# A change to a kernel

A Trainium2 kernel in raw Bass. Each change is traced through the code before it is run; then its result is given, and at the end why.

## The inputs

From the reference program:

~~~python
kernel_name = 'mk_gnn_ffn_d1_gnn_r32_7790d2'
~~~

The reference program's inputs, by name, type and shape:

~~~text
x: float32 [3125, 256]
src: int32 [50000]
dst: int32 [50000]
edge_attr_4: float32 [50000, 4]
edge_attr_8: float32 [50000, 8]
node_vec1: float32 [3125, 1]
L0_gnn_W_sc0: float32 [64, 64]
L0_gnn_W_sc1: float32 [64, 64]
L0_gnn_W_lin1_0: float32 [64, 64]
L0_gnn_W_lin1_1: float32 [64, 64]
L0_gnn_fc_w0: float32 [8, 64]
L0_gnn_fc_w1: float32 [64, 256]
L0_gnn_W_lin2_0: float32 [128, 64]
L0_gnn_W_lin2_1: float32 [128, 64]
L0_ffn_Wr: float32 [256, 8]
L0_ffn_W1s: float32 [256, 1024]
L0_ffn_b1s: float32 [1024]
L0_ffn_W2s: float32 [1024, 256]
L0_ffn_b2s: float32 [256]
L0_ffn_W1p: float32 [8, 256, 1024]
L0_ffn_b1p: float32 [8, 1024]
L0_ffn_W2p: float32 [8, 1024, 256]
L0_ffn_b2p: float32 [8, 256]
~~~

## The kernel

This version passes the check below. Parts that the changes do not touch are left out, as marked.

~~~python
from contextlib import ExitStack
import numpy as np
import concourse.bass as bass
from concourse import mybir
ALU = mybir.AluOpType
ACT = mybir.ActivationFunctionType
F32 = mybir.dt.float32
F32R = mybir.dt.float32r
I32 = mybir.dt.int32
AX_X = mybir.AxisListType.X
P = 128
NODES, FEAT, EDGES = 3125, 256, 50000
MUL, NB, RN, NUM_NEIGH = 64, 8, 64, 16.0
HID, EXPERTS = 1024, 8
EPS = 1e-5
NT = -(-NODES // P)
NPAD = NT * P
GROUP = 5
NG = NT // GROUP
C = 4
STEP = C * P
T = -(-EDGES // STEP)
EPAD = T * STEP
HALF = P // 2
SPAN = 64
BLOCKS = NPAD // SPAN
TOK = 256
SUB = TOK // P
# ... lines 29 to 42 stand in the diff
OUT_SCALE = C_X / float(np.sqrt(2 * MUL)) / float(np.sqrt(NUM_NEIGH)) / float(np.sqrt(RN))
INV_SQRT3 = 1.0 / float(np.sqrt(3.0))
def at(i, n=1):
    return bass.ds(i, n)
def gnn_moe_kernel(nc, x, src_t, dst_t, dst_w, sh_t, ele_t, z_t, w_sc0, w_sc1, w_l0, w_l1, fc0, fc1, w_20, w_21,
                   w_r, w1, b1, w2, b2, out):
    def dram(name, shape, dt=F32):
        return nc.dram_tensor(name, shape, dt, kind="Internal").ap()
# ... lines 51 to 59 stand in the diff
        ident = keep("ident", [P, P])
# ... lines 61 to 67 stand in the diff
        raw = keep("x_raw", [P, WW])
        whi0 = keep("x_whi0", [P, WW], F32R)
# ... lines 70 to 73 left out
        w_in, whi_done, wlo_done = (whole.enter_context(nc.semaphore(n)) for n in ("w_in", "whi_done", "wlo_done"))
        with ExitStack() as graph:
            def gkeep(name, shape, dt=F32):
                return graph.enter_context(nc.sbuf_tensor(name, shape, dt))
# ... lines 78 to 80 left out
            with ExitStack() as edges:
                def ekeep(name, shape, dt=F32):
                    return edges.enter_context(nc.sbuf_tensor(name, shape, dt))
# ... lines 84 to 96 left out
def chain_of(eng, sem):
    done = [0]
    def link(ins):
        done[0] += 1
        ins.then_inc(sem, 1)
        eng.wait_ge(sem, done[0])
# ... lines 103 to 106 left out
    ident, ones, earlier, iota_row = v["ident"], v["ones"], v["earlier"], v["iota_row"]
# ... lines 108 to 113 left out
        def sb(name, shape, dt=F32):
            return ctx.enter_context(nc.sbuf_tensor(name, shape, dt))
        def pb(name):
            return ctx.enter_context(nc.psum_tensor(name, [P, 512], F32))
        def sem(name):
            return ctx.enter_context(nc.semaphore(name))
# ... lines 120 to 150 left out
        z_in, w_in, dst_in, tab_in = sem("z_in"), sem("nw_in"), sem("dst_in"), sem("tab_in")
# ... lines 152 to 161 left out
        xn_ready, turned, xT_ready = sem("xn_ready"), sem("turned"), sem("xT_ready")
# ... lines 163 to 361 left out
def edge_block(nc, v):
    src_sb, dst_all, w0, fc_w = v["src_sb"], v["dst_all"], v["w0"], v["fc_w"]
    raw, w_in, iota_row = v["raw"], v["w_in"], v["iota_row"]
    first_node, rounds_i, y_sb = v["first_node"], v["rounds_i"], v["y_sb"]
    block_f, mask, residue = v["block_f"], v["mask"], v["residue"]
    h_tab, ele_t, sh_t, slots_d, out = v["h_tab"], v["ele_t"], v["sh_t"], v["slots_d"], v["out"]
    PART = STEP // 2
    RING = 7
# ... lines 370 to 373 left out
    with ExitStack() as ctx:
        def sb(name, shape, dt=F32):
            return ctx.enter_context(nc.sbuf_tensor(name, shape, dt))
        def pb(name):
            return ctx.enter_context(nc.psum_tensor(name, [P, 512], F32))
        def sem(name):
            return ctx.enter_context(nc.semaphore(name))
# ... lines 381 to 390 left out
        rows = [v["wlo0"][:, C * FEAT * i:C * FEAT * (i + 1)].bitcast(F32).rearrange("p (c a u) -> p c a u", c=C, a=4)
                for i in range(LENT)]
        rows += [sb(f"rows{i}", [P, C, 4, MUL])[:] for i in range(RING - LENT)]
# ... lines 394 to 405 stand in the diff
        row_in = [sem(f"row_in{i}") for i in range(RING)]
# ... lines 407 to 410 left out
        block = ctx.enter_context(nc.Block())
# ... lines 412 to 418 stand in the diff
                    for p in range(2):
# ... lines 420 to 424 left out
                                         ele_t[:, at(first_edge + PART * half, PART)]).then_inc(e_in[p], 16)
# ... lines 426 to 443 stand in the diff
                for t in range(T):
                    pool.wait_ge(prod_done, (r * T + t) * 2 + 2)
                    pool.sem_inc(gather_turn, 1)
                    for c in range(C):
                        pool.indirect_dma_start(
                            out=rows[t % RING][:, c, :, :].rearrange("p a u -> p (a u)"), out_offset=None, in_=h_tab,
                            in_offset=bass.IndirectOffsetOnAxis(ap=src_sb[:, t, c:c + 1], axis=0),
                        ).then_inc(row_in[t % RING], 16)
        @block.scalar
        def _(act):
            R = act.value_load(rounds_i[0:1, 0:1], min_val=1, max_val=BLOCKS + 1)
            def silu(r, j, p):
                act.wait_ge(hid_done, r * T + j + 1 + 2)
                act.wait_ge(w_done, r * T + j + 1)
                nc.scalar.activation(hid[p][:], psE[p][:, 0:PART], ACT.Silu,
                                     scale=1.0 / float(np.sqrt(NB))).then_inc(silu_done, 1)
# ... lines 460 to 600 left out
def update_block(nc, v):
    s_sb, y_sb, zo, ident, logits = v["s_sb"], v["y_sb"], v["zo"], v["ident"], v["logits"]
    xnew_d, xn_d, xT_d = v["xnew_d"], v["xn_d"], v["xT_d"]
    raw, whi0, wlo0, whi_done, wlo_done = v["raw"], v["whi0"], v["wlo0"], v["whi_done"], v["wlo_done"]
    WP = WW // (NG - 1)
    assert NG % 2 == 1 and WP * (NG - 1) == WW
    with ExitStack() as ctx:
        def sb(name, shape, dt=F32):
            return ctx.enter_context(nc.sbuf_tensor(name, shape, dt))
        def pb(name):
            return ctx.enter_context(nc.psum_tensor(name, [P, 512], F32))
        def sem(name):
            return ctx.enter_context(nc.semaphore(name))
        w2 = sb("u_w2", [P, 2, 2, P])
# ... lines 615 to 627 left out
        xhi = [v["cols_hi"], sb("u_xhi1", [P, KC, SH], F32R)]
        xlo = [v["cols_lo"], sb("u_xlo1", [P, KC, SH], F32R)]
        psY = [pb(f"u_psY{i}") for i in range(2)]
        psO = [pb(f"u_psO{i}") for i in range(2)]
        psX = [pb(f"u_psX{i}") for i in range(2)]
# ... lines 633 to 635 left out
        w_in, rows_out, cols_out = sem("u_w_in"), sem("u_rows_out"), sem("u_cols_out")
        w_ready, wzero, turned, yT_ready = sem("u_w_ready"), sem("u_wzero"), sem("u_turned"), sem("u_yT_ready")
# ... lines 638 to 647 left out
        def _(sp):
# ... lines 649 to 652 left out
            for part, half, side, cols, block_w in ((top, 0, 0, top, w_c), (bottom, 0, 0, bottom, w_c),
# ... lines 654 to 656 left out
                sp.dma_start(w2[part, half, side, cols], block_w).then_inc(w_in, 16)
            sp.dma_start(wr[:], v["w_r"].rearrange("(k p) e -> p k e", p=P)).then_inc(w_in, 16)
# ... lines 659 to 667 left out
                sp.sem_inc(x_ready, 1)
# ... lines 669 to 675 stand in the diff
            def store_cols(g, q, first_col):
                sp.wait_ge(lo_done, (g + 1) * GROUP + 2)
                for h, part in enumerate((xhi[q], xlo[q])):
                    sp.dma_start(xT_d[h, :, :, at(first_col, SH)], part[:].bitcast(F32)).then_inc(cols_out, 16)
# ... lines 680 to 690 left out
        def _(pool):
            pool.memset(w2[:], 0.0).then_inc(wzero, 1)
        @block.vector
        def _(dve):
            nc.vector.memset(eps[:], EPS)
            dve.wait_ge(w_in, 16 * 9)
# ... lines 697 to 707 left out
            def residual(g, j):
# ... lines 709 to 715 left out
                nc.vector.tensor_tensor(cols, cols, gnn[:, j, MUL:].rearrange("p (c u) -> p u c", c=3),
                                        ALU.add).then_inc(x_done, 1)
# ... lines 718 to 905 left out
def route_steps(nc, v, sb, dve, link, psR, psT):
    logits, pos_i, meta_i, counts_i = v["logits"], v["pos_i"], v["meta_i"], v["counts_i"]
    E = EXPERTS
    TALL = [P, NT, E]
# ... lines 910 to 922 left out
    slot = sb("r_slot", TALL)
    mine = sb("r_mine", TALL)
    need_i = sb("r_need_i", [P, E], I32)
    need = sb("r_need", [P, E])
# ... lines 927 to 933 stand in the diff
        return a.unsqueeze(2).to_broadcast(TALL)
# ... lines 935 to 978 left out
    def first_tiles():
        link(nc.vector.tensor_copy(ends[0][:], need[:]))
        at_, d = 0, 1
        while d < E:
            a, b = ends[at_], ends[1 - at_]
            nc.vector.tensor_copy(b[:, 0:d], a[:, 0:d])
# ... lines 985 to 990 stand in the diff
        link(nc.vector.tensor_tensor(slot[:], run[:], per_tile[:], ALU.subtract))
        link(nc.vector.tensor_tensor(slot[:], slot[:], rank[:], ALU.add))
        link(nc.vector.scalar_tensor_tensor(out=slot[:], in0=start[:].unsqueeze(1).to_broadcast(TALL),
                                            scalar=float(TOK), in1=slot[:], op0=ALU.mult, op1=ALU.add))
# ... lines 995 to 1008 stand in the diff
    with ExitStack() as ctx:
        def sb(name, shape, dt=F32):
            return ctx.enter_context(nc.sbuf_tensor(name, shape, dt))
# ... lines 1012 to 1021 stand in the diff
    return w[:, k * HID + P * f:k * HID + P * f + P]
# ... lines 1023 to 1027 left out
        ins = nc.tensor.matmul(ps, w1_part(w, k, f), x(k), start=(n == 0), stop=(n == len(terms) - 1))
    return ins
def down_product(nc, ps, hhi, hlo, whi, wlo, f):
    for n, (h, w) in enumerate(((hhi, whi), (hhi, wlo), (hlo, whi))):
        ins = nc.tensor.matmul(ps, h, w2_part(w, f), start=(f == 0 and n == 0), stop=(f == FC - 1 and n == 2))
    return ins
# ... lines 1034 to 1040 stand in the diff
        def pb(name):
            return ctx.enter_context(nc.psum_tensor(name, [P, 512], F32))
        def sem(name):
            return ctx.enter_context(nc.semaphore(name))
        xhi, xlo = v["cols_hi"], v["cols_lo"]
        xnew = sb("s_xnew", [P, GROUP, FEAT])
        hf = [sb(f"s_hf{i}", [P, SHH]) for i in range(4)]
        hhi = sb("s_hhi", [P, FC, SH], F32R)
# ... lines 1049 to 1056 stand in the diff
        shifted = sb("r_shifted", TALL)
        warm = sb("s_warm", [P, 2])
# ... lines 1059 to 1061 left out
        psB = [pb(f"s_psB{i}") for i in range(2)]
        psR, psT = pb("r_psR"), pb("r_psT")
# ... lines 1064 to 1072 stand in the diff
        r_consts, r_step, shift_done, exp_done = sem("r_consts"), sem("r_step"), sem("r_shift_done"), sem("r_exp_done")
        chosen_done, counted, placed = sem("r_chosen_done"), sem("r_counted"), sem("r_placed")
        router = dict(v, falling=falling, token_i=token_i, shifted=shifted, expd=expd, chosen=chosen,
                      shift_done=shift_done, exp_done=exp_done, chosen_done=chosen_done, counted=counted, placed=placed)
        block = ctx.enter_context(nc.Block())
        WP = WW // (NG - 1)
# ... lines 1079 to 1092 stand in the diff
            def store(tile):
                sp.dma_start(out[0:NPAD, :].rearrange("(t p) f -> p t f", p=P)[:, at(tile, GROUP), :], ob[:]
                             ).then_inc(o_out, 16)
            def load_columns(h, col):
                sp.wait_ge(up_done, (h + 1) * UP)
                for i, part in enumerate((xhi, xlo)):
                    sp.dma_start(part[:].bitcast(F32), xT_d[i, :, :, at(col, SH)]).then_inc(xT_in, 16)
# ... lines 1100 to 1107 stand in the diff
            store((NG - 1) * GROUP)
# ... lines 1109 to 1131 stand in the diff
        def _(pool):
# ... lines 1133 to 1163 stand in the diff
            nc.scalar.activation(warm[:, 0:1], v["ones"][:, 0:1], ACT.Exp)
            act.wait_ge(shift_done, 1)
            nc.scalar.activation(expd[:], shifted[:], ACT.Exp).then_inc(exp_done, 1)
            nc.scalar.activation(warm[:, 1:2], v["ones"][:, 0:1], ACT.Gelu)
            def hidden(g):
                def high(i):
                    f, half = i // 2, i % 2
                    act.wait_ge(gelu_done, g * UP + i + 1 + 4)
                    if i == 0:
                        act.wait_ge(down_done, g * GROUP + GROUP)
# ... lines 1174 to 1183 left out
            with act.Fori(0, NG - 1) as h:
                hidden(h)
                act.wait_ge(w_in, 64)
                part = at(h * WP, WP)
                nc.scalar.activation(whi[1][:, part], raw[:, part], ACT.Copy).then_inc(whi_part, 1)
            hidden(NG - 1)
            act.wait_ge(whi_part, NG - 1)
            act.sem_inc(whi_done, 1)
        @block.vector
        def _(dve):
# ... lines 1194 to 1196 left out
            def low(g, i):
# ... lines 1198 to 1200 left out
                nc.vector.tensor_tensor(hlo[:, f, cols], hf[i % 4][:], hhi[:, f, cols].bitcast(F32),
                                        ALU.subtract).then_inc(hlo_done, 1)
            def rows_ready(g):
# ... lines 1204 to 1206 left out
                dve.wait_ge(ob_free, g + 1)
            def output(g, j):
                t = g * GROUP + j
                dve.wait_ge(down_done, t + 1 + GROUP)
                nc.vector.tensor_tensor(biased[:, j % 2, :], psB[j % 2][:, 0:FEAT], b2_sb[:, 0, :], ALU.add
                                        ).then_inc(biased_done, 1)
                dve.wait_ge(biased_done, t + 1)
                nc.vector.tensor_tensor(ob[:, j, :], biased[:, j % 2, :], xnew[:, j, :], ALU.add
                                        ).then_inc(ob_done, 1)
# ... lines 1216 to 1264 left out
            dve.sem_inc(wlo_done, 1)
        @block.tensor
        def _(pe):
            pe.sem_inc(down_done, GROUP)
            def up(g, i):
                f, half = i // 2, i % 2
                pe.wait_ge(gelu_done, g * UP + i + 1)
                up_product(nc, psA[i % 4][:, 0:SHH], whi[0], wlo[0],
                           lambda k, half=half: xhi[:, k, SHH * half:SHH * half + SHH],
                           lambda k, half=half: xlo[:, k, SHH * half:SHH * half + SHH], f).then_inc(up_done, 1)
            def down(g, j):
                t = g * GROUP + j
                pe.wait_ge(ob_done, t + 1 if j == 0 else t)
# ... lines 1278 to 1282 left out
                ins.then_inc(down_done, 1)
            def count():
# ... lines 1285 to 1287 left out
                nc.tensor.matmul(psT[:, 0:NT * EXPERTS], v["ones"][:], flat, start=True, stop=True).then_inc(counted, 1)
# ... lines 1289 to 1293 left out
            with pe.Fori(0, NG - 1) as h:
                g = h + 1
                pe.wait_ge(xT_in, 32 * g)
                for i in range(UP):
# ... lines 1298 to 1306 stand in the diff
        def pb(name):
# ... lines 1308 to 1317 stand in the diff
        hhi = sb("q_hhi", [P, FC, TOK], F32R)
        hlo = sb("q_hlo", [P, FC, TOK], F32R)
        biased = sb("q_biased", [P, SUB, FEAT])
        ob = [sb(f"q_ob{m}", [P, FEAT]) for m in range(SUB)]
# ... lines 1322 to 1337 stand in the diff
            first = eng.value_load(counts_i[0:1, EXPERTS + e:EXPERTS + e + 1], min_val=LEAST * e, max_val=TILES - LEAST)
            return n, first
# ... lines 1340 to 1412 stand in the diff
        def _(dve):
# ... lines 1414 to 1433 stand in the diff
                nc.vector.tensor_copy(hhi[:, f, :], hf[f][:]).then_inc(hhi_done, 1)
            def low(s, f):
# ... lines 1436 to 1455 stand in the diff
                for f in range(FC):
# ... lines 1457 to 1478 stand in the diff
            output(first + n + 1, EXPERTS - 1)
# ... lines 1480 to 1486 stand in the diff
                        ins = nc.tensor.transpose(psX[:, TOK * k + P * m:TOK * k + P * m + P],
                                                  rows[:, m, P * k:P * k + P],
                                                  ident[:])
                ins.then_inc(turned, 1)
            def down(s, e, f, side):
                h = e % 2
                pe.wait_ge(hlo_done, s * FC + f + 1 + FC)
                if f == 0:
                    pe.wait_ge(ob_done, s * SUB + SUB)
# ... lines 1496 to 1501 left out
                if f == FC - 1:
                    ins.then_inc(down_done, 1)
            def tile(s, e, done=None):
                h = e % 2
                side = pe.snap(s % 2)
                if done is not None:
                    done_side = pe.snap(done[0] % 2)
                for f in range(FC):
                    if done is not None:
                        down(*done, f, done_side)
                    if f == 0:
                        pe.wait_ge(xlo_done, s + 2)
                    pe.wait_ge(gelu_done, s * FC + f + 1)
# ... lines 1515 to 1529 stand in the diff
            side = pe.snap(last % 2)
            for f in range(FC):
                down(last, EXPERTS - 1, f, side)
def kernel(**inputs):
# ... lines 1534 to 1536 left out
    def rows(m, n, mode="constant"):
        return np.pad(m, [(0, n - m.shape[0])] + [(0, 0)] * (m.ndim - 1), mode=mode)
    src = rows(a["src"], EPAD, "edge").reshape(T * C, P).T
    dst = rows(a["dst"], EPAD, "edge")
# ... lines 1541 to 1576 left out
~~~

## The check

Each version is built for the chip and then run in the instruction-level simulator with its race detector on. The run must end, and the outputs must be finite and agree with the reference within bounds. A version can fail by a data race, a semaphore race, a deadlock, NaN or inf, wrong values, a read of memory that it has not written, or a refusal by the build. The simulator fills memory that was never written with NaN and refuses most reads of bytes that still belong to an earlier tile. The race detector takes semaphore waits and drains, with what follows from them, as order. Queue order serves between TensorE's matmuls and transposes, except in the row-tile case below; on another engine it does not order a compute instruction's write after an earlier compute instruction's read, whatever the distance. It also counts as data races, when nothing orders them, two engines on one PSUM bank and 32-partition quadrant, reads included; two matmuls from different row tiles of one tiling mode into one bank and quadrant; and two Pool instructions in which different Q7 cores both read or both write the same 16 partitions, the cores being counted from each operand's start partition. A wait on an engine's compute instruction covers its earlier compute instructions. Most reads of SBUF or PSUM bytes last written under another tensor's name are refused, padding included.

## Change 1, to the kernel above

~~~diff
--- before.py
+++ after.py
@@ -29,14 +29,14 @@
 LEAST = 3
 TILES = 2 * NPAD // TOK + 2 + LEAST * (EXPERTS - 2)
 PIECES = 8
-SLOTS = T // 2 * TOK
-ROW = FEAT + 2
+PLACES = (TILES + 2) * SUB
+SLOTS = P * PLACES
 KC = FEAT // P
 FC = HID // P
 SH = GROUP * P
 SHH = SH // 2
 WW = KC * HID + FC * FEAT
-assert NG * GROUP == NT and T % 2 == 0 and T // 2 >= TILES + 1
+assert NG * GROUP == NT and T % 2 == 0
 C_S = float(np.float32(np.sin(np.pi / 8.0)))
 C_X = float(np.float32(np.cos(np.pi / 8.0)))
 INV_M = 1.0 / float(np.sqrt(MUL))
@@ -51,9 +51,9 @@
     h_tab = dram("h_tab", (NPAD, FEAT))
     span_d = dram("span_d", (T, 2))
     xnew_d = dram("xnew_d", (NPAD, FEAT))
-    xn_d = dram("xn_d", (NPAD, FEAT))
+    xn_d = dram("xn_d", (NPAD + P, FEAT))
     xT_d = dram("xT_d", (2, P, KC, NPAD - SH))
-    slots_d = dram("slots_d", (SLOTS, ROW))
+    slots_d = dram("slots_d", (SLOTS, 2), I32)
     with ExitStack() as whole:
         def keep(name, shape, dt=F32):
             return whole.enter_context(nc.sbuf_tensor(name, shape, dt))
@@ -61,7 +61,7 @@
         ones = keep("ones", [P, P])
         earlier = keep("earlier", [P, P])
         iota_row = keep("iota_row", [P, P])
-        counts_i = keep("counts_i", [1, 2 * EXPERTS], I32)
+        counts_i = keep("counts_i", [1, 2 * EXPERTS + 1], I32)
         pos_i = keep("pos_i", [P, NT, 2], I32)
         meta_i = keep("meta_i", [P, NT, 2, 2], I32)
         logits = keep("logits", [P, NT, EXPERTS])
@@ -394,12 +394,13 @@
         prod = [sb(f"prod{i}", [P, C, 8, MUL]) for i in range(2)]
         hot = [sb(f"hot{i}", [P, C, SPAN]) for i in range(2)]
         hots = [sb(f"hots{i}", [P, C, 4, SPAN]) for i in range(2)]
-        blank = sb("blank", [P, ROW])
+        blank = sb("blank", [P, FEAT])
+        empty = sb("empty", [P, PLACES, 2], I32)
         warm = sb("e_warm", [P, 1])
         psE = [pb(f"psE{i}") for i in range(2)]
         psW = [ctx.enter_context(nc.psum_tensor(f"psW{i}", [P, C, 4, MUL], F32)) for i in range(2)]
         psY = [pb(f"psY{i}") for i in range(2)]
-        z_out, all_blank = sem("z_out"), sem("all_blank")
+        z_out = sem("z_out")
         dve_step, pool_step, blank_set = sem("edve_step"), sem("epool_step"), sem("blank_set")
         e_in = [sem(f"ee_in{i}") for i in range(2)]
         sh_in = [sem(f"sh_in{i}") for i in range(2)]
@@ -412,7 +413,9 @@
         @block.sync
         def _(sp):
             sp.wait_ge(blank_set, 1)
-            sp.dma_start(out[NPAD:NPAD + P, :], blank[:, 0:FEAT]).then_inc(z_out, 16)
+            for dst in (out, v["xn_d"]):
+                sp.dma_start(dst[NPAD:NPAD + P, :], blank[:]).then_inc(z_out, 16)
+            sp.dma_start(slots_d.rearrange("(p n) c -> p n c", p=P), empty[:]).then_inc(z_out, 16)
             R = sp.value_load(rounds_i[0:1, 0:1], min_val=1, max_val=BLOCKS + 1)
             with sp.Fori(0, R) as r:
                 with sp.Fori(0, T // 2) as k:
@@ -426,18 +429,16 @@
                         first_sh = sp.snap(t * (4 * C))
                         sp.wait_ge(hots_done, r * T + t + 1)
                         sp.dma_start(sh_st[p][:], sh_t[:, at(first_sh, 4 * C)]).then_inc(sh_in[p], 16)
-                    first_slot = sp.snap(k * TOK)
-                    sp.dma_start(slots_d[at(first_slot, TOK), :].rearrange("(n p) f -> p n f", p=P),
-                                 blank[:].unsqueeze(1).to_broadcast([P, SUB, ROW])).then_inc(z_out, 16)
-            load_weights(sp, raw, v["w1"], v["w2"], 0, w_in)
-            sp.wait_ge(z_out, 16 + R * (16 * (T // 2)))
-            sp.sem_inc(all_blank, 1)
+            load_w1(sp, raw, v["w1"], 0, w_in)
+            load_w2(sp, raw, v["w2"], 0, w_in)
+            sp.wait_ge(z_out, 16 * 3)
             sp.wait_ge(w_in, 32)
         @block.gpsimd
         def _(pool):
             link = chain_of(pool, pool_step)
             link(pool.memset(blank[:], 0.0))
-            link(pool.iota(blank[:, FEAT:FEAT + 1].bitcast(I32), [[0, 1]], base=NPAD, channel_multiplier=1))
+            link(pool.memset(empty[:], 0))
+            link(pool.iota(empty[:, :, 0], [[0, PLACES]], base=NPAD, channel_multiplier=1))
             pool.sem_inc(blank_set, 1)
             R = pool.value_load(rounds_i[0:1, 0:1], min_val=1, max_val=BLOCKS + 1)
             with pool.Fori(0, R) as r:
@@ -669,7 +670,7 @@
             def store_rows(g, first):
                 sp.wait_ge(xn_done, (g + 1) * GROUP)
                 for src, dst in ((x_sb[:, at(first, GROUP), :], xnew_d), (xn[:], xn_d)):
-                    sp.dma_start(dst.rearrange("(t p) f -> p t f", p=P)[:, at(first, GROUP), :], src
+                    sp.dma_start(dst[0:NPAD, :].rearrange("(t p) f -> p t f", p=P)[:, at(first, GROUP), :], src
                                  ).then_inc(rows_out, 16)
                 sp.wait_ge(rows_out, 32 * (g + 1))
                 sp.sem_inc(rows_free, 1)
@@ -927,7 +928,10 @@
     need_f = sb("r_need_f", [P, E])
     ends = [sb(f"r_ends{k}", [P, E]) for k in range(2)]
     start = sb("r_start", [P, E])
-    pos = sb("r_pos", [P, NT])
+    pos = sb("r_pos", [P, NT, 2])
+    place_i = sb("r_place_i", [P, NT, 2], I32)
+    row_i = sb("r_row_i", [P, NT, 2], I32)
+    row = sb("r_row", [P, NT, 2])
     DOUBLINGS = (NT - 1).bit_length()
     run = running[DOUBLINGS % 2]
     def wide(a):
@@ -985,6 +989,8 @@
             link(nc.vector.tensor_tensor(b[:, d:], a[:, d:], a[:, 0:E - d], ALU.add))
             at_, d = 1 - at_, 2 * d
         link(nc.vector.tensor_tensor(start[:], ends[at_][:], need[:], ALU.subtract))
+        link(nc.vector.tensor_scalar(need_f[0:1, 0:1], ends[at_][0:1, E - 1:E], 2.0, None, ALU.subtract))
+        nc.vector.tensor_copy(counts_i[:, 2 * E:2 * E + 1], need_f[0:1, 0:1])
         nc.vector.tensor_copy(counts_i[:, 0:E], need[0:1, :])
         link(nc.vector.tensor_copy(counts_i[:, E:2 * E], start[0:1, :]))
     def slots():
@@ -995,14 +1001,22 @@
     def place():
         for k in range(2):
             link(nc.vector.tensor_tensor(mine[:], slot[:], hot[k][:], ALU.mult))
-            link(nc.vector.tensor_reduce(pos[:], mine[:], AX_X, ALU.add))
-            link(nc.vector.tensor_copy(pos_i[:, :, k], pos[:]))
+            link(nc.vector.tensor_reduce(pos[:, :, k], mine[:], AX_X, ALU.add))
+        link(nc.vector.tensor_copy(place_i[:], pos[:]))
+        link(nc.vector.tensor_single_scalar(row_i[:], place_i[:], P - 1, ALU.bitwise_and))
+        link(nc.vector.tensor_single_scalar(place_i[:], place_i[:], P.bit_length() - 1, ALU.logical_shift_right))
+        nc.vector.tensor_copy(row[:], row_i[:])
+        link(nc.vector.tensor_copy(pos[:], place_i[:]))
+        link(nc.vector.scalar_tensor_tensor(out=pos[:], in0=row[:], scalar=float(PLACES), in1=pos[:],
+                                            op0=ALU.mult, op1=ALU.add))
+        link(nc.vector.tensor_copy(pos_i[:], pos[:]))
         dve.sem_inc(v["placed"], 1)
     return (shift, softmax, best_value, best_expert, choose, gates, counts, doubling, tiles_needed, first_tiles,
             slots, place, DOUBLINGS)
-def load_weights(eng, raw, w1, w2, e, sem):
+def load_w1(eng, raw, w1, e, sem):
     eng.dma_start(raw[:, 0:KC * HID].rearrange("p (k f) -> p k f", k=KC),
                   w1[at(e)].rearrange("o (k p) f -> p (o k) f", p=P)).then_inc(sem, 16)
+def load_w2(eng, raw, w2, e, sem):
     eng.dma_start(raw[:, KC * HID:].rearrange("p (k f) -> p k f", k=FC),
                   w2[at(e)].rearrange("o (k p) f -> p (o k) f", p=P)).then_inc(sem, 16)
 def expert_blocks(nc, v):
@@ -1012,10 +1026,13 @@
         whi = [v["whi0"], sb("x_whi1", [P, WW], F32R)]
         wlo = [v["wlo0"], sb("x_wlo1", [P, WW], F32R)]
         b2_sb = sb("x_b2", [P, EXPERTS + 1, FEAT])
-        o_out = ctx.enter_context(nc.semaphore("o_out"))
-        slot_in = ctx.enter_context(nc.semaphore("slot_in"))
-        slot_tile = sb("x_slot_tile", [P, SUB, ROW])
-        shared = dict(v, o_out=o_out, slot_in=slot_in, slot_tile=slot_tile, whi=whi, wlo=wlo, b2_sb=b2_sb)
+        slot_rows = sb("x_slot_rows", [P, SUB, FEAT])
+        slot_index = sb("x_slot_index", [P, SUB], I32)
+        meta_all = sb("x_meta_all", [P, TILES + 2, SUB, 2], I32)
+        o_out, rows_in, index_set, gather_go, w1_in, w2_in = (ctx.enter_context(nc.semaphore(n)) for n in (
+            "o_out", "rows_in", "index_set", "gather_go", "w1_in", "w2_in"))
+        shared = dict(v, o_out=o_out, rows_in=rows_in, index_set=index_set, gather_go=gather_go, w1_in=w1_in, w2_in=w2_in,
+                      slot_rows=slot_rows, slot_index=slot_index, meta_all=meta_all, whi=whi, wlo=wlo, b2_sb=b2_sb)
         shared_block(nc, shared)
         routed_block(nc, shared)
 def w1_part(w, k, f):
@@ -1034,7 +1051,7 @@
 def shared_block(nc, v):
     raw, whi, wlo, b1_sb, b2_sb = v["raw"], v["whi"], v["wlo"], v["b1_sb"], v["b2_sb"]
     w1, w2, out, xT_d, xnew_d, xn_d, slots_d = (v[k] for k in ("w1", "w2", "out", "xT_d", "xnew_d", "xn_d", "slots_d"))
-    pos_i, meta_i = v["pos_i"], v["meta_i"]
+    pos_i, meta_i, meta_all = v["pos_i"], v["meta_i"], v["meta_all"]
     with ExitStack() as ctx:
         def sb(name, shape, dt=F32):
             return ctx.enter_context(nc.sbuf_tensor(name, shape, dt))
@@ -1049,8 +1066,6 @@
         hlo = sb("s_hlo", [P, FC, SH], F32R)
         biased = sb("s_biased", [P, 2, FEAT])
         ob = sb("s_ob", [P, GROUP, FEAT])
-        row = [[sb(f"s_row{j}{k}", [P, ROW]) for k in range(2)] for j in range(GROUP)]
-        pos_st = [sb(f"s_pos{j}", [P, 2], I32) for j in range(GROUP)]
         TALL = [P, NT, EXPERTS]
         falling = sb("r_falling", [P, EXPERTS])
         token_i = sb("r_token", [P, NT], I32)
@@ -1064,9 +1079,8 @@
         w_in, whi_done, wlo_done = v["w_in"], v["whi_done"], v["wlo_done"]
         b_in, xT_in, xnew_in = sem("s_b_in"), sem("s_xT_in"), sem("s_xnew_in")
         o_out = v["o_out"]
-        row_in = [sem(f"s_row_in{j}") for j in range(GROUP)]
-        sent = [sem(f"s_sent{j}") for j in range(GROUP)]
-        row_free, ob_free, row_go, pos_staged = sem("s_row_free"), sem("s_ob_free"), sem("s_row_go"), sem("s_pos_staged")
+        sent = [sem(f"s_sent{i}") for i in range(2)]
+        meta_in, ob_free, send_go = sem("s_meta_in"), sem("s_ob_free"), sem("s_send_go")
         up_done, gelu_done, hhi_done, hlo_done = sem("s_up_done"), sem("s_gelu_done"), sem("s_hhi_done"), sem("s_hlo_done")
         down_done, biased_done, ob_done = sem("s_down_done"), sem("s_biased_done"), sem("s_ob_done")
         whi_part, wlo_part = sem("s_whi_part"), sem("s_wlo_part")
@@ -1079,14 +1093,6 @@
         UP = 2 * FC
         @block.sync
         def _(sp):
-            def load_rows(turn, group):
-                first = [sp.snap((group * GROUP + j) * P) if turn is not None else (group * GROUP + j) * P
-                         for j in range(GROUP)]
-                for j in range(GROUP):
-                    if turn is not None:
-                        sp.wait_ge(row_free, turn * GROUP + j + 1)
-                    for k in range(2):
-                        sp.dma_start(row[j][k][:, 0:FEAT], xn_d[at(first[j], P), :]).then_inc(row_in[j], 16)
             def load_xnew(tile):
                 sp.dma_start(xnew[:], xnew_d.rearrange("(t p) f -> p t f", p=P)[:, at(tile, GROUP), :]
                              ).then_inc(xnew_in, 16)
@@ -1100,8 +1106,8 @@
             sp.dma_start(b2_sb[:], v["b2"].rearrange("(o e) f -> o e f", o=1).to_broadcast([P, EXPERTS + 1, FEAT])
                          ).then_inc(b_in, 16)
             load_xnew((NG - 1) * GROUP)
-            load_rows(None, NG - 1)
-            load_weights(sp, raw, w1, w2, 1, w_in)
+            load_w1(sp, raw, w1, 1, w_in)
+            load_w2(sp, raw, w2, 1, w_in)
             sp.sem_inc(ob_free, 1)
             load_columns(0, 0)
             sp.wait_ge(ob_done, GROUP + 1)
@@ -1109,23 +1115,19 @@
             load_xnew(0)
             sp.wait_ge(o_out, 16)
             sp.sem_inc(ob_free, 1)
-            load_rows(1, 0)
             with sp.Fori(1, NG - 1) as h:
                 col = sp.snap(h * SH)
                 tile = sp.snap(h * GROUP)
                 before = sp.snap((h - 1) * GROUP)
                 load_columns(h, col)
-                load_rows(h + 1, h)
                 sp.wait_ge(ob_done, (h + 1) * GROUP + 1)
                 store(before)
                 load_xnew(tile)
                 sp.wait_ge(o_out, (h + 1) * 16)
                 sp.sem_inc(ob_free, 1)
-            sp.wait_ge(row_free, NT + GROUP)
-            sp.dma_start(v["slot_tile"][:], slots_d[0:TOK, :].rearrange("(m p) f -> p m f", p=P)
-                         ).then_inc(v["slot_in"], 16)
             sp.wait_ge(wlo_done, 2)
-            load_weights(sp, raw, w1, w2, 2, w_in)
+            load_w1(sp, raw, w1, 2, v["w1_in"])
+            load_w2(sp, raw, w2, 2, v["w2_in"])
             sp.wait_ge(ob_done, NT + 1)
             store((NG - 2) * GROUP)
         @block.gpsimd
@@ -1133,31 +1135,22 @@
             pool.iota(falling[:], [[-1, EXPERTS]], base=EXPERTS, channel_multiplier=0,
                       allow_small_or_imprecise_dtypes=True)
             pool.iota(token_i[:], [[P, NT]], base=0, channel_multiplier=1).then_inc(r_consts, 1)
-            pool.sem_inc(row_free, GROUP)
             pool.wait_ge(placed, 1)
-            def send(g, group):
-                for j in range(GROUP):
-                    t = group * GROUP + j
-                    pool.wait_ge(row_free, g * GROUP + GROUP)
-                    pool.tensor_copy(pos_st[j][:], pos_i[:, at(t), :].rearrange("p o k -> p (o k)"))
-                    for k in range(2):
-                        ins = pool.tensor_copy(row[j][k][:, FEAT:ROW].bitcast(I32),
-                                               meta_i[:, at(t), k, :].rearrange("p o m -> p (o m)"))
-                    ins.then_inc(pos_staged, 1)
-                for j in range(GROUP):
-                    pool.wait_ge(pos_staged, g * GROUP + j + 1)
-                    pool.wait_ge(row_in[j], 32 * (g + 1))
-                    pool.sem_inc(row_go, 1)
-                    for k in range(2):
-                        pool.indirect_dma_start(
-                            out=slots_d, out_offset=bass.IndirectOffsetOnAxis(ap=pos_st[j][:, k:k + 1], axis=0),
-                            in_=row[j][k][:], in_offset=None).then_inc(sent[j], 16)
-                for j in range(GROUP):
-                    pool.wait_ge(sent[j], 32 * (g + 1))
-                    pool.sem_inc(row_free, 1)
-            send(0, NG - 1)
-            with pool.Fori(0, NG - 1) as h:
-                send(h + 1, h)
+            for t in range(NT):
+                g = t // GROUP
+                if t % GROUP == 0 and g > 1:
+                    pool.wait_ge(sent[g % 2], 32 * GROUP * (g // 2))
+                pool.sem_inc(send_go, 1)
+                for k in range(2):
+                    pool.indirect_dma_start(
+                        out=slots_d, out_offset=bass.IndirectOffsetOnAxis(ap=pos_i[:, t, k:k + 1], axis=0),
+                        in_=meta_i[:, t, k, :], in_offset=None).then_inc(sent[g % 2], 16)
+            pool.wait_ge(sent[0], 32 * GROUP * ((NG + 1) // 2))
+            pool.wait_ge(sent[1], 32 * GROUP * (NG // 2))
+            pool.dma_start(meta_all[:].rearrange("p n m c -> p (n m) c"), slots_d.rearrange("(p n) c -> p n c", p=P)
+                           ).then_inc(meta_in, 16)
+            pool.wait_ge(meta_in, 16)
+            gather_rows(nc, pool, v, 0)
         @block.scalar
         def _(act):
             act.sem_inc(gelu_done, 4)
@@ -1298,9 +1291,21 @@
                     up(g, i)
                 for j in range(GROUP):
                     down(g, j)
+def gather_rows(nc, pool, v, s):
+    index, rows, meta_all = v["slot_index"], v["slot_rows"], v["meta_all"]
+    for m in range(SUB):
+        ins = pool.tensor_copy(index[:, m:m + 1], meta_all[:, at(s), m, 0:1].rearrange("p o c -> p (o c)"))
+    ins.then_inc(v["index_set"], 1)
+    pool.wait_ge(v["index_set"], s + 1)
+    pool.sem_inc(v["gather_go"], 1)
+    for m in range(SUB):
+        pool.indirect_dma_start(
+            out=rows[:, m, :], out_offset=None, in_=v["xn_d"],
+            in_offset=bass.IndirectOffsetOnAxis(ap=index[:, m:m + 1], axis=0)).then_inc(v["rows_in"], 16)
 def routed_block(nc, v):
     raw, whi, wlo, b1_sb, b2_sb = v["raw"], v["whi"], v["wlo"], v["b1_sb"], v["b2_sb"]
-    w1, w2, out, slots_d, ident, counts_i = (v[k] for k in ("w1", "w2", "out", "slots_d", "ident", "counts_i"))
+    w1, w2, out, ident, counts_i = (v[k] for k in ("w1", "w2", "out", "ident", "counts_i"))
+    rows, meta_all = v["slot_rows"], v["meta_all"]
     with ExitStack() as ctx:
         def sb(name, shape, dt=F32):
             return ctx.enter_context(nc.sbuf_tensor(name, shape, dt))
@@ -1308,10 +1313,7 @@
             return ctx.enter_context(nc.psum_tensor(name, [P, 512], F32))
         def sem(name):
             return ctx.enter_context(nc.semaphore(name))
-        rows = v["slot_tile"]
-        meta = sb("q_meta", [P, 4, SUB, 2], I32)
         index = [sb(f"q_index{m}", [P, 1], I32) for m in range(SUB)]
-        xf = sb("q_xf", [P, KC, TOK])
         xhi = sb("q_xhi", [P, 2, KC, TOK], F32R)
         xlo = sb("q_xlo", [P, 2, KC, TOK], F32R)
         hf = [sb(f"q_hf{i}", [P, TOK]) for i in range(FC)]
@@ -1322,16 +1324,17 @@
         psA = [pb(f"q_psA{i}") for i in range(4)]
         psB = ctx.enter_context(nc.psum_tensor("q_psB", [P, 2, SUB, FEAT], F32))
         psX = pb("q_psX")
-        w_in, whi_done, wlo_done = v["w_in"], v["whi_done"], v["wlo_done"]
-        rows_in, added, add_go, ob_free = v["slot_in"], sem("q_added"), sem("q_add_go"), sem("q_ob_free")
-        w_go, rows_go, begun = sem("q_w_go"), sem("q_rows_go"), sem("q_begun")
-        turned, xf_done = sem("q_turned"), sem("q_xf_done")
-        xhi_done, xlo_done, meta_done = sem("q_xhi_done"), sem("q_xlo_done"), sem("q_meta_done")
+        rows_in, w1_in, w2_in = v["rows_in"], v["w1_in"], v["w2_in"]
+        added, add_go, ob_free = sem("q_added"), sem("q_add_go"), sem("q_ob_free")
+        begun, turned, split_go = sem("q_begun"), sem("q_turned"), sem("q_split_go")
+        xhi_done, xlo_done = sem("q_xhi_done"), sem("q_xlo_done")
+        w1_hi, w1_lo, w2_hi, w2_lo = sem("q_w1_hi"), sem("q_w1_lo"), sem("q_w2_hi"), sem("q_w2_lo")
         up_done, gelu_done, hhi_done, hlo_done = sem("q_up_done"), sem("q_gelu_done"), sem("q_hhi_done"), sem("q_hlo_done")
         down_done, biased_done, ob_done = sem("q_down_done"), sem("q_biased_done"), sem("q_ob_done")
         block = ctx.enter_context(nc.Block())
-        def within(value):
-            return nc.s_assert_within(value, 0, TILES - 1, skip_runtime_bounds_check_because=
+        HALF_W = PIECES // 2
+        def within(value, most=TILES - 1):
+            return nc.s_assert_within(value, 0, most, skip_runtime_bounds_check_because=
                                       "the experts' tiles add up to TILES at most")
         def extent(eng, e):
             n = eng.value_load(counts_i[0:1, e:e + 1], min_val=LEAST, max_val=TILES)
@@ -1340,73 +1343,80 @@
         def further(eng, n, first, tile):
             with eng.Fori(2, n) as i:
                 tile(within(first + i))
-        def piece(w, n):
+        def piece(w, part, n):
             width = WW // PIECES
-            return w[:, n * width:(n + 1) * width]
+            return w[:, (part * HALF_W + n) * width:(part * HALF_W + n + 1) * width]
         @block.sync
         def _(sp):
-            def load_next(s):
-                row = sp.snap((s + 1) * TOK)
-                sp.wait_ge(meta_done, s + 1 + 2)
-                sp.dma_start(rows[:], slots_d[at(row, TOK), :].rearrange("(m p) f -> p m f", p=P)).then_inc(rows_in, 16)
-            for e in range(EXPERTS):
-                n, first = extent(sp, e)
-                load_next(first)
-                load_next(within(first + 1))
-                if e + 3 <= EXPERTS:
-                    sp.wait_ge(wlo_done, (e + 1) * PIECES + 2)
-                    sp.sem_inc(w_go, 1)
-                    load_weights(sp, raw, w1, w2, e + 3, w_in)
-                further(sp, n, first, load_next)
-            n, first = extent(sp, EXPERTS - 1)
-            sp.wait_ge(rows_in, (first + n + 1) * 16)
-            sp.sem_inc(rows_go, 1)
+            for e in range(3, EXPERTS + 1):
+                sp.wait_ge(w1_lo, (e - 2) * HALF_W)
+                load_w1(sp, raw, w1, e, w1_in)
+                sp.wait_ge(w2_lo, (e - 2) * HALF_W)
+                load_w2(sp, raw, w2, e, w2_in)
         @block.gpsimd
         def _(pool):
             pool.sem_inc(ob_free, 3 * SUB)
+            def add(d, m):
+                pool.wait_ge(ob_done, d * SUB + m + 1 + 2 * SUB)
+                pool.sem_inc(add_go, 1)
+                pool.indirect_dma_start(
+                    out=out, out_offset=bass.IndirectOffsetOnAxis(ap=index[m][:], axis=0),
+                    in_=ob[m][:], in_offset=None, compute_op=ALU.add).then_inc(added, 16)
+            def landed(d, m):
+                pool.wait_ge(added, (d * SUB + m + 1) * 16)
+                pool.sem_inc(ob_free, 1)
+            def rows_of(s):
+                pool.wait_ge(turned, s)
+                gather_rows(nc, pool, v, s)
+            all_but_two = pool.value_load(counts_i[0:1, 2 * EXPERTS:2 * EXPERTS + 1], min_val=LEAST * EXPERTS - 2,
+                                          max_val=TILES - 2)
+            for s in range(1, 4):
+                rows_of(s)
             pool.wait_ge(v["o_out"], 16 * NG)
-            def tile(s):
+            with pool.Fori(0, all_but_two) as d:
+                add(d, 0)
+                rows_of(within(d + 4, TILES + 1))
+                landed(d, 0)
+                add(d, 1)
+                landed(d, 1)
+            for d in range(2):
                 for m in range(SUB):
-                    pool.wait_ge(ob_done, s * SUB + m + 1 + 2 * SUB)
-                    pool.sem_inc(add_go, 1)
-                    pool.indirect_dma_start(
-                        out=out, out_offset=bass.IndirectOffsetOnAxis(ap=index[m][:], axis=0),
-                        in_=ob[m][:], in_offset=None, compute_op=ALU.add).then_inc(added, 16)
-                    pool.wait_ge(added, (s * SUB + m + 1) * 16)
-                    pool.sem_inc(ob_free, 1)
-            for e in range(EXPERTS):
-                n, first = extent(pool, e)
-                tile(first)
-                tile(within(first + 1))
-                further(pool, n, first, tile)
+                    add(all_but_two + d, m)
+                    landed(all_but_two + d, m)
+            pool.wait_ge(rows_in, (all_but_two + 4) * SUB * 16)
         @block.scalar
         def _(act):
             act.sem_inc(gelu_done, 4)
             def columns(s):
+                side = act.snap(s % 2)
                 act.wait_ge(turned, s + 1)
                 act.wait_ge(xlo_done, s + 1)
-                nc.scalar.activation(xf[:].rearrange("p k n -> p (k n)"), psX[:], ACT.Copy).then_inc(xf_done, 1)
+                nc.scalar.activation(xhi[:, at(side), :, :].rearrange("p o k n -> p (o k n)"), psX[:], ACT.Copy
+                                     ).then_inc(xhi_done, 1)
             def tile(s, e, after=None):
                 for f in range(FC):
                     act.wait_ge(up_done, s * FC + f + 1)
                     act.wait_ge(hlo_done, s * FC + f + 1)
                     nc.scalar.activation(hf[f][:], psA[f % 4][:, 0:TOK], ACT.Gelu, bias=b1_sb[:, e + 1, f:f + 1]
                                          ).then_inc(gelu_done, 1)
-                    if f == 4:
+                    if f == 1:
                         columns(s + 1)
-                    if after is not None:
-                        after(f)
+                    if after is not None and f >= FC - HALF_W:
+                        after(f - (FC - HALF_W))
             columns(0)
             for e in range(EXPERTS):
                 n, first = extent(act, e)
-                def split(f, e=e, first=first):
-                    if f == 0:
-                        if e > 0:
-                            act.wait_ge(down_done, first + 2)
-                        act.wait_ge(w_in, e * 32 + 32 * 3)
-                    nc.scalar.activation(piece(whi[e % 2], f), piece(raw, f), ACT.Copy).then_inc(whi_done, 1)
-                tile(first, e)
-                tile(within(first + 1), e, split if e + 1 < EXPERTS else None)
+                def split_w2(i, e=e, first=first):
+                    if i == 0:
+                        act.wait_ge(down_done, first + 1)
+                        act.wait_ge(w2_in, 16 * e)
+                    nc.scalar.activation(piece(whi[(e + 1) % 2], 1, i), piece(raw, 1, i), ACT.Copy).then_inc(w2_hi, 1)
+                def split_w1(i, e=e):
+                    if i == 0:
+                        act.wait_ge(w1_in, 16 * (e + 1))
+                    nc.scalar.activation(piece(whi[e % 2], 0, i), piece(raw, 0, i), ACT.Copy).then_inc(w1_hi, 1)
+                tile(first, e, split_w2 if e > 0 else None)
+                tile(within(first + 1), e, split_w1 if e + 1 < EXPERTS else None)
                 act.sem_inc(begun, 1)
                 further(act, n, first, lambda s, e=e: tile(s, e))
         @block.vector
@@ -1414,20 +1424,12 @@
             dve.sem_inc(hlo_done, FC)
             dve.sem_inc(ob_done, 2 * SUB)
             dve.sem_inc(biased_done, 2 * SUB)
-            dve.sem_inc(meta_done, 2)
             dve.sem_inc(xlo_done, 1)
             def split_x(s):
                 side = dve.snap(s % 2)
-                slot = dve.snap(s % 4)
-                dve.wait_ge(xf_done, s + 1)
-                nc.vector.tensor_copy(xhi[:, at(side), :, :].rearrange("p o k n -> p (o k) n"), xf[:]
-                                      ).then_inc(xhi_done, 1)
-                nc.vector.tensor_copy(meta[:, at(slot), :, :].rearrange("p o m c -> p (o m) c"),
-                                      rows[:, :, FEAT:ROW].bitcast(I32)
-                                      ).then_inc(meta_done, 1)
                 dve.wait_ge(xhi_done, s + 1)
-                nc.vector.tensor_tensor(xlo[:, at(side), :, :].rearrange("p o k n -> p (o k) n"), xf[:],
-                                        xhi[:, at(side), :, :].rearrange("p o k n -> p (o k) n").bitcast(F32),
+                nc.vector.tensor_tensor(xlo[:, at(side), :, :].rearrange("p o k n -> p (o k n)"), psX[:],
+                                        xhi[:, at(side), :, :].rearrange("p o k n -> p (o k n)").bitcast(F32),
                                         ALU.subtract).then_inc(xlo_done, 1)
             def high(s, f):
                 dve.wait_ge(gelu_done, s * FC + f + 1 + 4)
@@ -1436,20 +1438,19 @@
                 dve.wait_ge(hhi_done, s * FC + f + 1)
                 nc.vector.tensor_tensor(hlo[:, f, :], hf[f][:], hhi[:, f, :].bitcast(F32), ALU.subtract
                                         ).then_inc(hlo_done, 1)
-            def output(ahead, e):
-                side = dve.snap(ahead % 2)
-                slot = dve.snap((ahead + 2) % 4)
-                dve.wait_ge(meta_done, ahead + 1)
-                dve.wait_ge(ob_free, ahead * SUB + SUB)
-                dve.wait_ge(down_done, ahead + 1)
+            def output(s, e):
+                side = dve.snap(s % 2)
+                done = within(s - 2)
+                dve.wait_ge(ob_free, s * SUB + SUB)
+                dve.wait_ge(down_done, s + 1)
                 for m in range(SUB):
-                    nc.vector.tensor_copy(index[m][:], meta[:, at(slot), m, 0:1].rearrange("p o c -> p (o c)"))
+                    nc.vector.tensor_copy(index[m][:], meta_all[:, at(done), m, 0:1].rearrange("p o c -> p (o c)"))
                     nc.vector.tensor_tensor(biased[:, m, :], psB[:, at(side), m, :].rearrange("p o f -> p (o f)"),
                                             b2_sb[:, e + 1, :], ALU.add).then_inc(biased_done, 1)
                 for m in range(SUB):
-                    dve.wait_ge(biased_done, ahead * SUB + m + 1)
+                    dve.wait_ge(biased_done, s * SUB + m + 1)
                     nc.vector.tensor_scalar(ob[m][:], biased[:, m, :],
-                                            meta[:, at(slot), m, 1:2].rearrange("p o c -> p (o c)").bitcast(F32),
+                                            meta_all[:, at(done), m, 1:2].rearrange("p o c -> p (o c)").bitcast(F32),
                                             None, ALU.mult).then_inc(ob_done, 1)
             def tile(s, e, done=None, after=None):
                 high(s, 0)
@@ -1457,22 +1458,28 @@
                     if f + 1 < FC:
                         high(s, f + 1)
                     low(s, f)
-                    if f == 1 and done is not None:
+                    if f == 0 and done is not None:
                         output(*done)
-                    if f == 5:
+                    if f == 2:
                         split_x(s + 1)
-                    if after is not None:
-                        after(f)
+                    if after is not None and f >= FC - HALF_W:
+                        after(f - (FC - HALF_W))
             split_x(0)
             for e in range(EXPERTS):
                 n, first = extent(dve, e)
-                def split(f, e=e):
-                    dve.wait_ge(whi_done, e * PIECES + f + 1 + 2)
-                    nc.vector.tensor_tensor(piece(wlo[e % 2], f), piece(raw, f), piece(whi[e % 2], f).bitcast(F32),
-                                            ALU.subtract).then_inc(wlo_done, 1)
-                tile(first, e, (first, e - 1) if e > 0 else None)
+                def split_w2(i, e=e):
+                    dve.wait_ge(w2_hi, (e - 1) * HALF_W + i + 1)
+                    w = (e + 1) % 2
+                    nc.vector.tensor_tensor(piece(wlo[w], 1, i), piece(raw, 1, i), piece(whi[w], 1, i).bitcast(F32),
+                                            ALU.subtract).then_inc(w2_lo, 1)
+                def split_w1(i, e=e):
+                    dve.wait_ge(w1_hi, e * HALF_W + i + 1)
+                    w = e % 2
+                    nc.vector.tensor_tensor(piece(wlo[w], 0, i), piece(raw, 0, i), piece(whi[w], 0, i).bitcast(F32),
+                                            ALU.subtract).then_inc(w1_lo, 1)
+                tile(first, e, (first, e - 1) if e > 0 else None, split_w2 if e > 0 else None)
                 tile(within(first + 1), e, (within(first + 1), e - 1) if e > 0 else None,
-                     split if e + 1 < EXPERTS else None)
+                     split_w1 if e + 1 < EXPERTS else None)
                 dve.sem_inc(begun, 1)
                 further(dve, n, first, lambda s, e=e: tile(s, e, (s, e)))
             output(first + n, EXPERTS - 1)
@@ -1480,7 +1487,7 @@
         @block.tensor
         def _(pe):
             def turn(s):
-                pe.wait_ge(rows_in, (s + 1) * 16)
+                pe.wait_ge(rows_in, (s + 1) * SUB * 16)
                 pe.wait_ge(xlo_done, s + 1)
                 for k in range(KC):
                     for m in range(SUB):
@@ -1515,15 +1522,19 @@
                     up_product(nc, psA[f % 4][:, 0:TOK], whi[1 - h], wlo[1 - h],
                                lambda k: xhi[:, at(side), k, :].rearrange("p o n -> p (o n)"),
                                lambda k: xlo[:, at(side), k, :].rearrange("p o n -> p (o n)"), f).then_inc(up_done, 1)
-                    if f == 2:
+                    if f == 1:
                         turn(s + 1)
             pe.sem_inc(down_done, 2)
             turn(0)
             for e in range(EXPERTS):
                 n, first = extent(pe, e)
-                pe.wait_ge(wlo_done, e * PIECES + 2)
-                pe.sem_inc(begun, 1)
+                if e > 0:
+                    pe.wait_ge(w1_lo, e * HALF_W)
+                    pe.sem_inc(begun, 1)
                 tile(first, e, (within(first - 1), e - 1) if e > 0 else None)
+                if e > 0:
+                    pe.wait_ge(w2_lo, e * HALF_W)
+                    pe.sem_inc(begun, 1)
                 tile(within(first + 1), e, (first, e))
                 further(pe, n, first, lambda s, e=e: tile(s, e, (within(s - 1), e)))
             last = within(first + n - 1)
~~~

### Trace

**Step 1. Hunks, in order.**
- Constants: `ROW` goes, `PLACES = (TILES + 2) * SUB`, `SLOTS = P * PLACES`.
- DRAM: `xn_d` gains P rows; `slots_d` becomes `(SLOTS, 2)` I32. `counts_i` gains one column.
- Edge block: `blank` narrows, `empty` is new, three blanking DMAs on `z_out`, `all_blank` removed, weight load split in two.
- `store_rows`: `dst[0:NPAD, :]`.
- Router: `pos` takes both choices; `place_i`, `row_i`, `row`; extra `counts_i` column from `need_f`.
- `expert_blocks`: `slot_rows`, `slot_index`, `meta_all`, six semaphores.
- Shared block: row staging removed; 50 scatters on `sent[0..1]`; `meta_all` load; first gather.
- Routed block: rows gathered by Pool; `xf` removed; ACT writes `xhi` and DVE `xlo` from `psX`; weights split in W1 and W2 halves; Pool loop restructured.

**Step 2. Place arithmetic.** NT=25, NPAD=3200, TILES=25+2+18=45, PLACES=94, SLOTS=12032. Slot number 256s+128m+p becomes row `(pos & 127) * 94 + (pos >> 7)` = 94p+2s+m. The load `"(p n) c -> p n c"` puts that at partition p, place 2s+m, which is `meta_all[p, s, m]`. Values stay below 12032, exact in fp32. In `place` each dependent instruction follows a `link`; the unlinked `tensor_copy(row[:], row_i[:])` is covered by the next link, and `pos` is rewritten only after the linked read into `place_i`. The mapping agrees on both sides.

**Step 3. Extra count.** `ends[at_]` holds inclusive sums, so its last entry is N, the total tiles, and N-2 is stored at column 16. `need_f` is written under a link before the copy reads it. Its earlier use is in left-out lines; each of the printed steps is linked, so an earlier read would be over. Range 22 to 43 matches `LEAST * EXPERTS - 2` and `TILES - 2`.

**Step 4. Blanking.** Are the bytes written before being read? `memset(empty)` is linked before `iota(empty[:, :, 0])`, then `blank_set`. SP waits for it, issues three DMAs and ends with `wait_ge(z_out, 16 * 3)`, the full sum. An unused place holds index 3200+p and gate 0; rows 3200 to 3327 of `xn_d` are zeroed and exist. Those indices are distinct inside one accumulating DMA. No printed line waits on `all_blank`.

**Step 5. Scatters.** NG=5. Each group issues 10 DMAs, 160 counts. At g=2 the wait is `sent[0] >= 160`, only group 0 having been issued on it; g=3 waits `sent[1] >= 160`; g=4 waits `sent[0] >= 320`, groups 0 and 2. The end waits 480 and 320. Each asks for all that was issued, so the Trainium skill's DMA page's warning about two DMAs filling one count does not bite. `pos_i` and `meta_i` are no longer copied, but are kept tensors that precede `placed`. Then `meta_in` is waited for before `gather_rows(…, 0)` reads `meta_all`.

**Step 6. Gathers.** Gather s raises `rows_in` by 32; `turn(s)` waits `(s + 1) * 32`. `rows_of(s)` waits `turned >= s`, so `turn(s-1)` is over, hence gather s-1 landed and both `rows` and `index` are free. One pair is in flight. The index copy is fenced by `index_set >= s + 1`. Numbers run 0, then 1 to 3, then d+4 for d=0..N-3, so 0..N+1, N+2 gathers; the last wait is `(N - 2 + 4) * 32`. It agrees. Largest s is 46, the last of `TILES + 2` = 47. `rows_of(N+1)` needs turned N+1: `turn(0)` and one per tile make N+1.

**Step 7. Can Pool and the tiles lock up?** At d=0, `add(0,0)` waits `ob_done >= 5`, given by `output(2)` in DVE tile 2 at f=0. `output(2)` waits `ob_free >= 6` (the seed) and `down_done >= 3` (seed 2, down of tile 0 in PE tile 1). `rows_of(4)` waits turned 4, `turn(3)`, in PE tile 2 at f=1; that needs gather 3 (already issued) and `xlo_done >= 4`, from `split_x(2)` in DVE tile 1. `output(3)` needs `ob_free >= 8`, both landings of d=0, which need only turned 4. Middle trip d: `turn(d+3)` needs gather d+3 from trip d-1. Last: the final trip's `turn(N)` is in tile N-1; then `output(N)` and `output(N+1)` feed the adds after the loop. The `o_out` wait stands after `rows_of(3)`, and the shared stores do not depend on the routed block. No cycle.

**Step 8. `psX`, `xhi`, `xlo`.** ACT `columns(s)` waits `turned >= s+1` and `xlo_done >= s+1`; DVE waits `xhi_done >= s+1` and reads `psX` after ACT; PE `turn(s+1)` waits `xlo_done >= s+2`. So the bank has one user at a time. Does ACT overwrite an `xhi` side still read by matmuls? `columns(s+1)` overwrites the side of tile s-1; `turn(s+1)` comes after up f=1 of tile s, and the Trainium skill's tensor engine page has matmuls complete in program order, so `turned` covers them. The `xlo` write inherits it through `xhi_done`. Operands: one PSUM input for the subtraction, 512 columns on both sides, F32R output as in the weight splits.

**Step 9. Weights.** `piece(w, 0, n)` is columns 0..2047, W1; part 1 is W2. `split_w1` at e writes `whi[e%2]`, last read by ups of expert e-1. ACT is past `up_done` of tile first+1, f=4, so they are over. `split_w2` at e writes the W2 half last read by expert e-2, whose last tile is at most first-4; `down_done >= first+1` covers tiles up to first-2. PE waits `w1_lo >= 4e` before ups of e and `w2_lo >= 4e` before `down(first, e)`. Expert 0 uses `whi[1]`, filled in the shared block.
Loads: `w1_in` 16(e+1) with index 2 from the shared block; e=6 wants 112, seven loads. `w2_in` 16e; e=7 wants 112. SP order W1(3), W2(3), W1(4) follows the split order e=0 W1, e=1 W2, e=1 W1. `raw` is reloaded only after `w1_lo` or `w2_lo`, after both readers. The halves close too.

**Step 10. Output.** `done = s - 2` matches the tile whose down has parity s%2, and the expert argument follows (first and first+1 take e-1). `ob`, `index` and `biased` are rewritten after `ob_free >= 2s+2`, hence after landing of tile s-3 and its `ob_done`. Adds never overlap: each `landed` precedes the next `add`.

**Step 11. Space.** The edge block gains about 750 bytes per partition; its total cannot be formed from the printed lines. The expert blocks drop ten staged rows, `xf` and `q_meta`, against a 752-byte `meta_all`.

**Step 12. Weighing.** No printed line leaves a fault. Remaining risk: up to 20 scatters of short descriptors queued, the unseen use of `need_f`, edge-block space, and builder handling of unsnapped `at(done)`. The riskiest new access is ACT's write to `xhi`, closed by `act.wait_ge(turned, s + 1)` with PE's completion order. A pass is forecast.

Verdict before the run: it passes the check (chance of passing: 80 in 100).

### Result

The version passed the check.

## Why change 1 passed

A near version failed with a semaphore race:

~~~text
SemaphoreRace: Pool (I-6558) waits for semaphore $204 s_sent >= 32, which can be met by Pool (I-6462) (incremented it to 16), Pool (I-6465) (incremented it to 32) and also by Pool (I-6553) (incremented it to 432), Pool (I-6556) (incremented it to 448): on hardware the wait may pass after either.
~~~

From that version to this one (the hunks that bear on the fault; 3 others are left out):

~~~diff
--- before.py
+++ after.py
@@ -1078,5 +1080,6 @@
         b_in, xT_in, xnew_in = sem("s_b_in"), sem("s_xT_in"), sem("s_xnew_in")
         o_out = v["o_out"]
-        sent, meta_in, ob_free, send_go = sem("s_sent"), sem("s_meta_in"), sem("s_ob_free"), sem("s_send_go")
+        sent = [sem(f"s_sent{i}") for i in range(2)]
+        meta_in, ob_free, send_go = sem("s_meta_in"), sem("s_ob_free"), sem("s_send_go")
         up_done, gelu_done, hhi_done, hlo_done = sem("s_up_done"), sem("s_gelu_done"), sem("s_hhi_done"), sem("s_hlo_done")
         down_done, biased_done, ob_done = sem("s_down_done"), sem("s_biased_done"), sem("s_ob_done")
@@ -1089,5 +1092,4 @@
         WP = WW // (NG - 1)
         UP = 2 * FC
-        AHEAD = 14
         @block.sync
         def _(sp):
@@ -1136,12 +1138,14 @@
             pool.wait_ge(placed, 1)
             for t in range(NT):
-                if t >= AHEAD:
-                    pool.wait_ge(sent, 32 * (t - AHEAD + 1))
+                g = t // GROUP
+                if t % GROUP == 0 and g > 1:
+                    pool.wait_ge(sent[g % 2], 32 * GROUP * (g // 2))
                 pool.sem_inc(send_go, 1)
                 for k in range(2):
                     pool.indirect_dma_start(
                         out=slots_d, out_offset=bass.IndirectOffsetOnAxis(ap=pos_i[:, t, k:k + 1], axis=0),
-                        in_=meta_i[:, t, k, :], in_offset=None).then_inc(sent, 16)
-            pool.wait_ge(sent, 32 * NT)
+                        in_=meta_i[:, t, k, :], in_offset=None).then_inc(sent[g % 2], 16)
+            pool.wait_ge(sent[0], 32 * GROUP * ((NG + 1) // 2))
+            pool.wait_ge(sent[1], 32 * GROUP * (NG // 2))
             pool.dma_start(meta_all[:].rearrange("p n m c -> p (n m) c"), slots_d.rearrange("(p n) c -> p n c", p=P)
                            ).then_inc(meta_in, 16)
~~~

The easiest place to break is the pacing of the 50 scatters. The near version had one semaphore: `if t >= AHEAD: pool.wait_ge(sent, 32 * (t - AHEAD + 1))`, with `AHEAD = 14`. At t=14 it waits for 32 while 28 DMAs, worth 448, have been issued on `sent`. The message says this: `>= 32` can be met by I-6462 and I-6465, and also by I-6553 and I-6556, which carry it to 432 and 448, the pair of t=13.

The deciding rule comes from the message, and the Trainium skill's DMA page states the same: DMAs in flight on one semaphore can fill each other's count, so a partial sum names no particular DMA.

The passing version increments `sent[g % 2]` and waits before a group reuses its semaphore: `sent[0] >= 160` with only group 0 issued on it, `sent[1] >= 160` with only group 1, `sent[0] >= 320` with groups 0 and 2. The closing waits ask for 480 and 320, all that was issued. Up to 20 scatters stay queued, yet every wait asks for its semaphore's full sum.

The gathers and adds keep the rule too: `pool.wait_ge(turned, s)` leaves one gather pair in flight, and `landed` precedes the next `add`.

On a chip. No chip run of this version is shown, and a pass in the simulator leaves that open.

The trace in hindsight. The forecast was right. Step 5 decided it: recounted, 160, 160, 320, then 480 and 320 are each the total issued on that semaphore at that point, and it named the DMA rule that the near version broke. Step 6 carries the same argument to `rows_in`, ending at 32(N+2).

A statement of step 3 is false. It says "each of the printed steps is linked"; `nc.vector.tensor_copy(counts_i[:, 0:E], need[0:1, :])` and the copy from `need_f` are not, and the next link covers them.

Step 3's earlier use of `need_f` and step 11's edge-block space rested on left-out lines. The pass settles both doubts for the checker, along with the queued scatters and `at(done)`.

To carry over. When a loop of DMAs is paced by semaphore waits, compare each awaited value with the total already issued on that semaphore: a smaller value can be filled by later DMAs unless their increments are ordered after the ones the wait counts, while alternating semaphores waited to their full sums are sound.
